# A change to a kernel

A Trainium2 kernel in Tile for eight cores. Each change is traced through the code before it is run; then its result is given, and at the end why.

## The inputs

From the reference program:

~~~python
kernel_name = 'mk_xattn_ffn_d1_seqx_r4_575066'
~~~

The reference program's inputs, by name, type and shape, before any split over the cores:

~~~text
x: bfloat16 [4, 1024, 256]
ctx_768: bfloat16 [4, 64, 192]
L0_xattn_Wq: bfloat16 [256, 256]
L0_xattn_bq: bfloat16 [256]
L0_xattn_Wk: bfloat16 [192, 256]
L0_xattn_bk: bfloat16 [256]
L0_xattn_Wv: bfloat16 [192, 256]
L0_xattn_bv: bfloat16 [256]
L0_xattn_Wo: bfloat16 [256, 256]
L0_xattn_bo: bfloat16 [256]
L0_ffn_gate_w: bfloat16 [8, 256]
L0_ffn_sh_gate: bfloat16 [512, 256]
L0_ffn_sh_up: bfloat16 [512, 256]
L0_ffn_sh_down: bfloat16 [256, 512]
L0_ffn_eg: bfloat16 [8, 512, 256]
L0_ffn_eu: bfloat16 [8, 512, 256]
L0_ffn_ed: bfloat16 [8, 256, 512]
~~~

## The kernel

This version passes the check below.

~~~python
import numpy as np
import ml_dtypes
import concourse.bass as bass
from concourse import mybir
from concourse.kernels.custom_comms.mesh import tile_mesh_allgather_device
BF = mybir.dt.bfloat16
F32 = mybir.dt.float32
ALU = mybir.AluOpType
ACT = mybir.ActivationFunctionType
AX = mybir.AxisListType
GROUPS = [list(range(8))]
EPS = 1e-5
CLAMP = 10000.0
def input_shard_spec():
    ab = ("core_a", "core_b")
    all3 = ("core_a", "core_b", "hbm")
    return {
        "x": (ab, "hbm", None),
        "ctx_768": (ab, None, None),
        "L0_ffn_eg": (all3, None, None),
        "L0_ffn_eu": (all3, None, None),
        "L0_ffn_ed": (all3, None, None),
    }
def _consts():
    c = np.zeros((128, 128 + 8 + 2 + 1024), np.float32)
    c[:, :128] = np.eye(128)
    p = np.arange(128)
    c[:, 128:136] = (p[:, None] // 16 == np.arange(8)[None, :])
    c[:, 136:138] = (p[:, None] // 64 == np.arange(2)[None, :])
    neg = np.zeros((16, 8, 128), np.float32)
    for hp in range(8):
        for q in range(128):
            neg[2 * hp + q // 64, hp, q] = -1.0
    c[:16, 138:] = neg.reshape(16, 1024)
    return c.astype(ml_dtypes.bfloat16)
def kernel(tc, ins, outs):
    nc = tc.nc
    out = outs[0]
    V, S, G, T, SY = nc.vector, nc.scalar, nc.gpsimd, nc.tensor, nc.sync
    x = ins["x"][0]
    ctx = ins["ctx_768"][0]
    with tc.sbuf_pool(name="w", bufs=1) as wp, tc.sbuf_pool(name="work", bufs=2) as kp, \
            tc.psum_pool(name="ps", bufs=1) as pp:
        def ps(name, bufs=6):
            return pp.tile([128, 512], F32, tag="mm", bufs=bufs, name=name)
        def pst(name):
            return pp.tile([128, 1024], BF, tag="tr", bufs=2, name=name)
        con = wp.tile([128, 1162], BF, name="con")
        ctab = nc.inline_tensor(_consts(), name="ctab")
        x_sb = wp.tile([128, 4, 256], BF, name="x_sb")
        SY.dma_start(out=x_sb[:], in_=x.rearrange("(p j) d -> p j d", j=4))
        S.dma_start(out=con[:], in_=ctab[:, :])
        ident = con[:, 0:128]
        mask8 = con[:, 128:136]
        mask2 = con[:, 136:138]
        negind = con[0:16, 138:1162].rearrange("p (h q) -> p h q", h=8)
        ctx2 = wp.tile([128, 192], BF, name="ctx2")
        S.dma_start(out=ctx2[0:64, :], in_=ctx)
        S.dma_start(out=ctx2[64:128, :], in_=ctx)
        weg = wp.tile([128, 4, 256], BF, name="weg")
        weu = wp.tile([128, 4, 256], BF, name="weu")
        wed = wp.tile([128, 2, 512], BF, name="wed")
        SY.dma_start(out=weg[:], in_=ins["L0_ffn_eg"][0].rearrange("(a p) d -> p a d", p=128))
        SY.dma_start(out=weu[:], in_=ins["L0_ffn_eu"][0].rearrange("(a p) d -> p a d", p=128))
        SY.dma_start(out=wed[:], in_=ins["L0_ffn_ed"][0].rearrange("(b p) h -> p b h", p=128))
        wq = wp.tile([128, 2, 256], BF, name="wq")
        S.dma_start(out=wq[:], in_=ins["L0_xattn_Wq"].rearrange("(b p) d -> p b d", p=128))
        wk = wp.tile([128, 2, 256], BF, name="wk")
        wv = wp.tile([128, 2, 256], BF, name="wv")
        for t, n in ((wk, "L0_xattn_Wk"), (wv, "L0_xattn_Wv")):
            S.dma_start(out=t[:, 0, :], in_=ins[n][0:128, :])
            S.dma_start(out=t[0:64, 1, :], in_=ins[n][128:192, :])
        wo = wp.tile([128, 2, 256], BF, name="wo")
        S.dma_start(out=wo[:], in_=ins["L0_xattn_Wo"].rearrange("(b p) d -> p b d", p=128))
        bqk = wp.tile([128, 4], BF, name="bqk")
        with nc.allow_non_contiguous_dma(reason="bias columns"):
            SY.dma_start(out=bqk[:, 0:2], in_=ins["L0_xattn_bq"].rearrange("(b p) -> p b", p=128))
            SY.dma_start(out=bqk[:, 2:4], in_=ins["L0_xattn_bk"].rearrange("(b p) -> p b", p=128))
        bvo = wp.tile([128, 2, 256], BF, name="bvo")
        SY.dma_start(out=bvo[:, 0, :], in_=ins["L0_xattn_bv"][:].unsqueeze(0).to_broadcast([128, 256]))
        SY.dma_start(out=bvo[:, 1, :], in_=ins["L0_xattn_bo"][:].unsqueeze(0).to_broadcast([128, 256]))
        gw = wp.tile([8, 256], BF, name="gw")
        SY.dma_start(out=gw[:], in_=ins["L0_ffn_gate_w"][:, :])
        sg = wp.tile([128, 4, 256], BF, name="sg")
        su = wp.tile([128, 4, 256], BF, name="su")
        sd = wp.tile([128, 2, 512], BF, name="sd")
        SY.dma_start(out=sg[:], in_=ins["L0_ffn_sh_gate"].rearrange("(a p) d -> p a d", p=128))
        SY.dma_start(out=su[:], in_=ins["L0_ffn_sh_up"].rearrange("(a p) d -> p a d", p=128))
        SY.dma_start(out=sd[:], in_=ins["L0_ffn_sh_down"].rearrange("(b p) h -> p b h", p=128))
        own = wp.tile([128, 3, 1024], BF, name="own")
        shw = wp.tile([128, 3, 1024], BF, name="shw")
        wall = wp.tile([128, 8, 3, 1024], BF, name="wall")
        def wtrans(dst, g_, u_, d_):
            for k, src in ((0, g_), (1, u_)):
                pt = pst("wt")
                for b in range(2):
                    for a in range(4):
                        o = b * 512 + a * 128
                        T.transpose(pt[:, o:o + 128], src[:, a, b * 128:(b + 1) * 128], ident)
                V.tensor_copy(dst[:, k, :], pt[:])
            pt = pst("wt")
            for a in range(4):
                for b in range(2):
                    o = a * 256 + b * 128
                    T.transpose(pt[:, o:o + 128], d_[:, b, a * 128:(a + 1) * 128], ident)
            S.copy(dst[:, 2, :], pt[:])
        wtrans(own, weg, weu, wed)
        tile_mesh_allgather_device(
            tc, wall[:].rearrange("p e k f -> p e (k f)"), own[:].rearrange("p k f -> p (k f)"),
            "R p f -> S p R f", replica_groups=GROUPS)
        epsc = wp.tile([128, 1], F32, name="epsc")
        G.memset(epsc[:], EPS)
        def layernorm_stats(src_tiles, name):
            st = kp.tile([128, 4, 6], F32, name=name + "st")
            mv = kp.tile([128, 4, 2], F32, name=name + "mv")
            rs = kp.tile([128, 4], F32, name=name + "rs")
            for j in range(4):
                V.bn_stats(st[:, j, :], src_tiles[:, j, :])
                V.bn_aggr(mv[:, j, :], st[:, j, :])
            S.activation(rs[:], mv[:, :, 1], ACT.Ln, bias=epsc[:])
            S.activation(rs[:], rs[:], ACT.Exp, scale=-0.5)
            return mv, rs
        mv, rs = layernorm_stats(x_sb, "l1")
        xn = wp.tile([128, 4, 256], BF, name="xn")
        for j in range(4):
            V.tensor_scalar(xn[:, j, :], x_sb[:, j, :], mv[:, j, 0:1], rs[:, j:j + 1],
                            ALU.subtract, ALU.mult)
        def transpose_act(src, name):
            dst = wp.tile([128, 2, 512], BF, name=name)
            pt = pst(name + "p")
            for b in range(2):
                for j in range(4):
                    o = b * 512 + j * 128
                    T.transpose(pt[:, o:o + 128], src[:, j, b * 128:(b + 1) * 128], ident)
            S.copy(dst[:].rearrange("p b t -> p (b t)"), pt[:])
            return dst
        xnT = transpose_act(xn, "xnT")
        ctxT = wp.tile([128, 2, 128], BF, name="ctxT")
        pt = pst("ctxp")
        T.transpose(pt[:, 0:128], ctx2[:, 0:128], ident)
        T.transpose(pt[0:64, 128:256], ctx2[:, 128:192], ident)
        V.tensor_copy(ctxT[:, 0, :], pt[:, 0:128])
        V.tensor_copy(ctxT[0:64, 1, :], pt[0:64, 128:256])
        kps = ps("kps")
        for b in range(2):
            T.matmul(kps[:, b * 64:(b + 1) * 64], wk[:, 0, b * 128:(b + 1) * 128], ctxT[:, 0, 0:64],
                     start=True, stop=False)
            T.matmul(kps[:, b * 64:(b + 1) * 64], wk[0:64, 1, b * 128:(b + 1) * 128], ctxT[0:64, 1, 0:64],
                     start=False, stop=True)
        kT = wp.tile([128, 2, 64], BF, name="kT")
        for b in range(2):
            V.tensor_scalar(kT[:, b, :], kps[:, b * 64:(b + 1) * 64], bqk[:, 2 + b:3 + b], None, ALU.add)
        KB = wp.tile([128, 2, 8, 64], BF, name="KB")
        for b in range(2):
            G.tensor_tensor(KB[:, b], kT[:, b, :].unsqueeze(1).to_broadcast([128, 8, 64]),
                            mask8.unsqueeze(2).to_broadcast([128, 8, 64]), ALU.mult)
        vps = ps("vps")
        T.matmul(vps[:, 0:256], ctxT[:, 0, :], wv[:, 0, :], start=True, stop=False)
        T.matmul(vps[:, 0:256], ctxT[0:64, 1, :], wv[0:64, 1, :], start=False, stop=True)
        v2 = wp.tile([128, 256], BF, name="v2")
        V.tensor_tensor(v2[:], vps[:, 0:256], bvo[:, 0, :], ALU.add)
        VB = wp.tile([128, 8, 2, 17], BF, name="VB")
        for h2 in range(2):
            G.tensor_scalar(VB[:, :, h2, 0:16], v2[:].rearrange("p (h t d) -> p h t d", h=8, t=2)[:, :, h2, :],
                            mask2[:, h2:h2 + 1], None, ALU.mult)
            G.tensor_copy(VB[:, :, h2, 16], mask2[:, h2:h2 + 1].to_broadcast([128, 8]))
        qT = wp.tile([128, 2, 512], BF, name="qT")
        for b in range(2):
            qp = ps("qp")
            for k in range(2):
                T.matmul(qp[:], wq[:, k, b * 128:(b + 1) * 128], xnT[:, k, :], start=(k == 0), stop=(k == 1))
            V.tensor_scalar(qT[:, b, :], qp[:], bqk[:, b:b + 1], 0.25, ALU.add, ALU.mult)
        mx = wp.tile([128, 4, 16], F32, name="mx")
        for j in range(4):
            for b in range(2):
                sp = ps("sp")
                T.matmul(sp[:], qT[:, b, j * 128:(j + 1) * 128], KB[:, b].rearrange("p h k -> p (h k)"),
                         start=True, stop=True)
                V.tensor_reduce(mx[:, j, b * 8:(b + 1) * 8], sp[:].rearrange("p (h k) -> p h k", h=8),
                                AX.X, ALU.max)
        mb = wp.tile([128, 4, 16], BF, name="mb")
        V.tensor_scalar(mb[:], mx[:], CLAMP, -CLAMP, ALU.min, ALU.max)
        mT = wp.tile([16, 512], BF, name="mT")
        pt = pst("mtp")
        for j in range(4):
            T.transpose(pt[0:16, j * 128:(j + 1) * 128], mb[:, j, :], ident)
        V.tensor_copy(mT[:], pt[0:16, 0:512])
        PT = wp.tile([128, 8, 512], BF, name="PT")
        for hp in range(8):
            b, i = hp // 4, hp % 4
            sp = ps("st")
            T.matmul(sp[:], KB[:, b].rearrange("p h k -> p (h k)")[:, i * 128:(i + 1) * 128], qT[:, b, :],
                     start=True, stop=True, skip_group_check=True)
            V.tensor_scalar(sp[:], sp[:], CLAMP, -CLAMP, ALU.min, ALU.max)
            T.matmul(sp[:], negind[:, hp, :], mT[:], start=False, stop=True, skip_group_check=True)
            S.activation(PT[:, hp, :], sp[:], ACT.Exp)
        xb = wp.tile([128, 4, 256], F32, name="xb")
        for j in range(4):
            G.tensor_tensor(xb[:, j, :], x_sb[:, j, :], bvo[:, 1, :], ALU.add)
        x1 = wp.tile([128, 4, 256], F32, name="x1")
        on = wp.tile([128, 4, 256], BF, name="on")
        for j in range(4):
            op = ps("op")
            ov = op[:, 0:272].rearrange("p (h c) -> p h c", c=17)
            for hp in range(8):
                T.matmul(op[:, hp * 34:(hp + 1) * 34], PT[:, hp, j * 128:(j + 1) * 128],
                         VB[:, hp].rearrange("p t d -> p (t d)"), start=True, stop=True)
            rc = kp.tile([128, 16], F32, name="rc")
            V.reciprocal(rc[:], ov[:, :, 16])
            V.tensor_tensor(on[:, j, :].rearrange("p (h d) -> p h d", d=16), ov[:, :, 0:16],
                            rc[:].unsqueeze(2).to_broadcast([128, 16, 16]), ALU.mult)
        oT = transpose_act(on, "oT")
        for j in range(4):
            ap_ = ps("ap_")
            for k in range(2):
                T.matmul(ap_[:, 0:256], oT[:, k, j * 128:(j + 1) * 128], wo[:, k, :], start=(k == 0), stop=(k == 1))
            V.tensor_tensor(x1[:, j, :], ap_[:, 0:256], xb[:, j, :], ALU.add)
        mv, rs = layernorm_stats(x1, "l2")
        x2 = wp.tile([128, 4, 256], F32, name="x2")
        x2h = wp.tile([128, 4, 256], BF, name="x2h")
        x2l = wp.tile([128, 4, 256], BF, name="x2l")
        for j in range(4):
            V.tensor_scalar(x2[:, j, :], x1[:, j, :], mv[:, j, 0:1], rs[:, j:j + 1], ALU.subtract, ALU.mult)
            S.copy(x2h[:, j, :], x2[:, j, :])
            G.tensor_tensor(x2l[:, j, :], x2[:, j, :], x2h[:, j, :], ALU.subtract)
        hT = transpose_act(x2h, "hT")
        lT = transpose_act(x2l, "lT")
        gwT = wp.tile([128, 2, 8], BF, name="gwT")
        pt = pst("gwp")
        for b in range(2):
            T.transpose(pt[:, b * 8:(b + 1) * 8], gw[:, b * 128:(b + 1) * 128], ident[0:8, 0:8])
        V.tensor_copy(gwT[:].rearrange("p b e -> p (b e)"), pt[:, 0:16])
        comb = wp.tile([128, 4, 8], F32, name="comb")
        lp = ps("lp")
        for j in range(4):
            n = 0
            for src in (hT, lT):
                for b in range(2):
                    T.matmul(lp[:, j * 8:(j + 1) * 8], src[:, b, j * 128:(j + 1) * 128], gwT[:, b, :],
                             start=(n == 0), stop=(n == 3))
                    n += 1
        lg = wp.tile([128, 4, 8], F32, name="lg")
        V.tensor_copy(lg[:].rearrange("p j e -> p (j e)"), lp[:, 0:32])
        m8 = wp.tile([128, 4, 8], F32, name="m8")
        for j in range(4):
            V.max(m8[:, j, :], lg[:, j, :])
        dl = wp.tile([128, 4, 8], F32, name="dl")
        V.tensor_tensor(dl[:], lg[:], m8[:, :, 0:1].to_broadcast([128, 4, 8]), ALU.subtract)
        S.activation(dl[:], dl[:], ACT.Exp)
        sel = wp.tile([128, 4, 8], F32, name="sel")
        V.tensor_tensor(sel[:], lg[:], m8[:, :, 1:2].to_broadcast([128, 4, 8]), ALU.is_ge)
        V.tensor_tensor(dl[:], dl[:], sel[:], ALU.mult)
        den = wp.tile([128, 4], F32, name="den")
        V.tensor_reduce(den[:], dl[:], AX.X, ALU.add)
        V.reciprocal(den[:], den[:])
        V.tensor_tensor(comb[:], dl[:], den[:].unsqueeze(2).to_broadcast([128, 4, 8]), ALU.mult)
        acc = x1
        for e in range(9):
            w_ = shw if e == 0 else wall[:, e - 1]
            if e == 0:
                wtrans(shw, sg, su, sd)
            hu = kp.tile([128, 4, 512], BF, name="hu")
            for a in range(4):
                gp = ps("gp")
                up = ps("up")
                for k, dst in ((0, gp), (1, up)):
                    for b in range(2):
                        o = b * 512 + a * 128
                        T.matmul(dst[:], w_[:, k, o:o + 128], hT[:, b, :], start=(b == 0), stop=(b == 1))
                si = kp.tile([128, 512], BF, name="si")
                S.activation(si[:], gp[:], ACT.Silu)
                V.tensor_tensor(hu[:, a, :], up[:], si[:], ALU.mult)
            for j in range(4):
                yp = ps("yp")
                for a in range(4):
                    T.matmul(yp[:, 0:256], hu[:, a, j * 128:(j + 1) * 128], w_[:, 2, a * 256:(a + 1) * 256],
                             start=(a == 0), stop=(a == 3))
                if e == 0:
                    V.tensor_tensor(acc[:, j, :], yp[:, 0:256], acc[:, j, :], ALU.add)
                else:
                    V.scalar_tensor_tensor(acc[:, j, :], yp[:, 0:256], comb[:, j, e - 1:e], acc[:, j, :],
                                           ALU.mult, ALU.add)
        ob = wp.tile([128, 1024], BF, name="ob")
        V.tensor_copy(ob[:], acc[:].rearrange("p j d -> p (j d)"))
        oall = wp.tile([128, 8, 1024], BF, name="oall")
        tile_mesh_allgather_device(tc, oall[:], ob[:], "R p f -> S p R f", replica_groups=GROUPS)
        SY.dma_start(out=out[:, :, :].flatten_outer_dims().rearrange("(r p j) d -> p r j d", r=8, p=128), in_=oall[:].rearrange("p r (j d) -> p r j d", j=4))
~~~

## The check

Each version is built for the chip and then run in the instruction-level simulator with its race detector on. The run must end, and the outputs must be finite and agree with the reference within bounds. A version can fail by a data race, a semaphore race, a deadlock, NaN or inf, wrong values, a read of memory that it has not written, or a refusal by the build. The simulator fills memory that was never written with NaN and refuses most reads of bytes that still belong to an earlier tile. Tile gives a tile its slot at its first write; tiles of one tag take their slots in the order in which the code first writes them, while other ready work may be reordered; a deadlock over slots is found when the kernel is built. The race detector takes semaphore waits and drains, with what follows from them, as order. Queue order serves between TensorE's matmuls and transposes, except in the row-tile case below; on another engine it does not order a compute instruction's write after an earlier compute instruction's read, whatever the distance. It also counts as data races, when nothing orders them, two engines on one PSUM bank and 32-partition quadrant, reads included; two matmuls from different row tiles of one tiling mode into one bank and quadrant; and two Pool instructions in which different Q7 cores both read or both write the same 16 partitions, the cores being counted from each operand's start partition. A wait on an engine's compute instruction covers its earlier compute instructions. Most reads of SBUF or PSUM bytes last written under another tensor's name are refused, padding included.

## Change 1, to the kernel above

~~~diff
--- before.py
+++ after.py
@@ -3,8 +3,14 @@
 import concourse.bass as bass
 from concourse import mybir
 from concourse.kernels.custom_comms.mesh import tile_mesh_allgather_device
+from concourse.libnrt import PhysicalAddress, get_dma_mask_from_physical, logical_to_physical_core_id
 BF = mybir.dt.bfloat16
 F32 = mybir.dt.float32
+F16 = mybir.dt.float16
+U16 = mybir.dt.uint16
+I32 = mybir.dt.int32
+NS = 960
+NENG = 2
 ALU = mybir.AluOpType
 ACT = mybir.ActivationFunctionType
 AX = mybir.AxisListType
@@ -32,25 +38,51 @@
         for q in range(128):
             neg[2 * hp + q // 64, hp, q] = -1.0
     c[:16, 138:] = neg.reshape(16, 1024)
-    return c.astype(ml_dtypes.bfloat16)
+    p2 = np.zeros((128, 128 + 128 + 8 + 2), np.float32)
+    p2[:, 0:128] = (p[:, None] < p[None, :])
+    p2[:, 128:256] = 1.0
+    p2[:, 256:264] = np.arange(8)
+    p2[:, 264] = p
+    p2[:, 265] = p + 128
+    return np.concatenate([c, p2], 1).astype(ml_dtypes.bfloat16)
+def _f32c():
+    c = np.zeros((128, 44), np.float32)
+    c[:, 0:3] = 64 * np.arange(1, 4)
+    c[:, 28:36] = 448 - 64 * np.arange(8)
+    c[:, 36:44] = 64 * np.arange(8)
+    c[:, 4:12] = 1
+    c[:, 12:28] = np.arange(16)
+    return c
 def kernel(tc, ins, outs):
     nc = tc.nc
     out = outs[0]
     V, S, G, T, SY = nc.vector, nc.scalar, nc.gpsimd, nc.tensor, nc.sync
+    pid = nc.sync.partition_id()
     x = ins["x"][0]
     ctx = ins["ctx_768"][0]
     with tc.sbuf_pool(name="w", bufs=1) as wp, tc.sbuf_pool(name="work", bufs=2) as kp, \
             tc.psum_pool(name="ps", bufs=1) as pp:
-        def ps(name, bufs=6):
+        def ps(name, bufs=5):
             return pp.tile([128, 512], F32, tag="mm", bufs=bufs, name=name)
         def pst(name):
             return pp.tile([128, 1024], BF, tag="tr", bufs=2, name=name)
-        con = wp.tile([128, 1162], BF, name="con")
+        con = wp.tile([128, 1428], BF, name="con")
         ctab = nc.inline_tensor(_consts(), name="ctab")
         x_sb = wp.tile([128, 4, 256], BF, name="x_sb")
         SY.dma_start(out=x_sb[:], in_=x.rearrange("(p j) d -> p j d", j=4))
         S.dma_start(out=con[:], in_=ctab[:, :])
         ident = con[:, 0:128]
+        ltri = con[:, 1162:1290]
+        ones = con[:, 1290:1418]
+        io8 = con[:, 1418:1426]
+        tokc = con[:, 1426:1428]
+        fctab = nc.inline_tensor(_f32c(), name="fctab")
+        ck = wp.tile([128, 44], F32, name="ck")
+        S.dma_start(out=ck[:], in_=fctab[:, :])
+        iotab = nc.inline_tensor(np.broadcast_to(np.arange(NS), (128, NS)).astype(np.float16), name="iotab")
+        iot = wp.tile([128, NS], F16, name="iot")
+        S.dma_start(out=iot[:], in_=iotab[:, :])
+        iofp = iot[:]
         mask8 = con[:, 128:136]
         mask2 = con[:, 136:138]
         negind = con[0:16, 138:1162].rearrange("p (h q) -> p h q", h=8)
@@ -198,7 +230,7 @@
         for j in range(4):
             G.tensor_tensor(xb[:, j, :], x_sb[:, j, :], bvo[:, 1, :], ALU.add)
         x1 = wp.tile([128, 4, 256], F32, name="x1")
-        on = wp.tile([128, 4, 256], BF, name="on")
+        on = xn
         for j in range(4):
             op = ps("op")
             ov = op[:, 0:272].rearrange("p (h c) -> p h c", c=17)
@@ -216,13 +248,13 @@
                 T.matmul(ap_[:, 0:256], oT[:, k, j * 128:(j + 1) * 128], wo[:, k, :], start=(k == 0), stop=(k == 1))
             V.tensor_tensor(x1[:, j, :], ap_[:, 0:256], xb[:, j, :], ALU.add)
         mv, rs = layernorm_stats(x1, "l2")
-        x2 = wp.tile([128, 4, 256], F32, name="x2")
         x2h = wp.tile([128, 4, 256], BF, name="x2h")
         x2l = wp.tile([128, 4, 256], BF, name="x2l")
         for j in range(4):
-            V.tensor_scalar(x2[:, j, :], x1[:, j, :], mv[:, j, 0:1], rs[:, j:j + 1], ALU.subtract, ALU.mult)
-            S.copy(x2h[:, j, :], x2[:, j, :])
-            G.tensor_tensor(x2l[:, j, :], x2[:, j, :], x2h[:, j, :], ALU.subtract)
+            x2 = kp.tile([128, 256], F32, name="x2")
+            V.tensor_scalar(x2[:], x1[:, j, :], mv[:, j, 0:1], rs[:, j:j + 1], ALU.subtract, ALU.mult)
+            S.copy(x2h[:, j, :], x2[:])
+            G.tensor_tensor(x2l[:, j, :], x2[:], x2h[:, j, :], ALU.subtract)
         hT = transpose_act(x2h, "hT")
         lT = transpose_act(x2l, "lT")
         gwT = wp.tile([128, 2, 8], BF, name="gwT")
@@ -230,58 +262,205 @@
         for b in range(2):
             T.transpose(pt[:, b * 8:(b + 1) * 8], gw[:, b * 128:(b + 1) * 128], ident[0:8, 0:8])
         V.tensor_copy(gwT[:].rearrange("p b e -> p (b e)"), pt[:, 0:16])
-        comb = wp.tile([128, 4, 8], F32, name="comb")
-        lp = ps("lp")
-        for j in range(4):
+        S.preload_act_table_set("silu_and_others")
+        oall = wp.tile([128, 8, 1024], BF, name="oall")
+        obs = wp.tile([128, 1024], BF, name="obs")
+        wtrans(shw, sg, su, sd)
+        def route(hh):
+            lp = ps("lp")
+            for j in range(2):
+                n = 0
+                for src in (hT, lT):
+                    for b in range(2):
+                        c = (2 * hh + j) * 128
+                        T.matmul(lp[:, j * 8:(j + 1) * 8], src[:, b, c:c + 128], gwT[:, b, :],
+                                 start=(n == 0), stop=(n == 3))
+                        n += 1
+            lg = kp.tile([128, 2, 8], F32, name="lg")
+            V.tensor_copy(lg[:].rearrange("p j e -> p (j e)"), lp[:, 0:16])
+            m8 = kp.tile([128, 2, 8], F32, name="m8")
+            ix = kp.tile([128, 2, 8], U16, name="ix")
+            for j in range(2):
+                V.max(m8[:, j, :], lg[:, j, :])
+                V.max_index(ix[:, j, :], m8[:, j, :], lg[:, j, :])
+            oh = kp.tile([128, 2, 2, 8], BF, name="oh")
+            for k in range(2):
+                V.tensor_tensor(oh[:, k], io8.unsqueeze(1).to_broadcast([128, 2, 8]),
+                                ix[:, :, k:k + 1].to_broadcast([128, 2, 8]), ALU.is_equal)
+            sel = kp.tile([128, 2, 8], BF, name="sel")
+            V.tensor_tensor(sel[:], oh[:, 0], oh[:, 1], ALU.add)
+            cn = ps("cn")
+            T.matmul(cn[:, 0:8], ltri, sel[:, 0, :], start=True, stop=True)
+            T.matmul(cn[:, 8:16], ltri, sel[:, 1, :], start=True, stop=False)
+            T.matmul(cn[:, 8:16], ones, sel[:, 0, :], start=False, stop=True)
+            T.matmul(cn[:, 16:24], ones, sel[:, 0, :], start=True, stop=False)
+            T.matmul(cn[:, 16:24], ones, sel[:, 1, :], start=False, stop=True)
+            nb4 = kp.tile([128, 8, 3], F32, name="nb4")
+            V.tensor_tensor(nb4[:], cn[:, 16:24].unsqueeze(2).to_broadcast([128, 8, 3]),
+                            ck[:, 0:3].unsqueeze(1).to_broadcast([128, 8, 3]), ALU.is_gt)
+            nb = kp.tile([128, 8], F32, name="nb")
+            V.tensor_reduce(nb[:], nb4[:], AX.X, ALU.add)
+            en = kp.tile([128, 8], F32, name="en")
+            V.tensor_tensor_scan(en[:], ck[:, 4:12], nb[:], 0.0, ALU.mult, ALU.add)
+            eb3 = kp.tile([1, 8, 7], F32, name="eb3")
+            V.tensor_tensor(eb3[:], en[0:1, 0:7].unsqueeze(1).to_broadcast([1, 8, 7]),
+                            ck[0:1, 12:20].unsqueeze(2).to_broadcast([1, 8, 7]), ALU.is_le)
+            eb = kp.tile([1, 8], I32, name="eb")
+            with nc.allow_low_precision(reason="small integers"):
+                V.tensor_reduce(eb[:], eb3[:], AX.X, ALU.add)
+            df = kp.tile([128, 8], F32, name="df")
+            V.tensor_tensor(df[:], en[:], nb[:], ALU.subtract)
+            V.scalar_tensor_tensor(df[:], df[:], 64.0, ck[:, 28:36], ALU.mult, ALU.add)
+            rk = cn[:, 0:16].rearrange("p (j e) -> p j e", j=2)
+            sl = kp.tile([128, 2, 8], F32, name="sl")
+            V.scalar_tensor_tensor(sl[:], rk, 64.0, df[:].unsqueeze(1).to_broadcast([128, 2, 8]), ALU.is_ge, ALU.mult)
+            V.tensor_tensor(sl[:], sl[:], rk, ALU.add)
+            V.tensor_tensor(sl[:], sl[:], ck[:, 36:44].unsqueeze(1).to_broadcast([128, 2, 8]), ALU.add)
+            pm = kp.tile([128, 2, 2, 8], F32, name="pm")
+            for k in range(2):
+                V.tensor_tensor(pm[:, k], oh[:, k], sl[:], ALU.mult)
+            pos = kp.tile([128, 2, 2], F32, name="pos")
+            V.tensor_reduce(pos[:], pm[:], AX.X, ALU.add)
+            P = kp.tile([128, 2, 2, NS], BF, name="P")
+            PP = kp.tile([128, 2, NS], BF, name="PP")
+            for j in range(2):
+                for k in range(2):
+                    V.tensor_scalar(P[:, k, j, :], iofp, pos[:, k, j:j + 1], None, ALU.is_equal)
+                V.tensor_tensor(PP[:, j, :], P[:, 0, j, :], P[:, 1, j, :], ALU.add)
+            wt = kp.tile([128, 2, 2, 3], BF, name="wt")
+            wf = kp.tile([128, 2, 2], F32, name="wf")
+            dl = kp.tile([128, 2], F32, name="dl")
+            V.tensor_tensor(dl[:], m8[:, :, 0], m8[:, :, 1], ALU.subtract)
+            S.activation(dl[:], dl[:], ACT.Tanh, scale=0.5)
+            V.tensor_scalar(wf[:, 0, :], dl[:], 0.5, 0.5, ALU.mult, ALU.add)
+            V.tensor_scalar(wf[:, 1, :], dl[:], -0.5, 0.5, ALU.mult, ALU.add)
+            V.tensor_copy(wt[:, :, :, 0], tokc.unsqueeze(1).to_broadcast([128, 2, 2]))
+            V.tensor_copy(wt[:, :, :, 1], wf[:])
+            V.tensor_tensor(wt[:, :, :, 2], wf[:], wt[:, :, :, 1], ALU.subtract)
+            return eb, P, PP, wt
+        def dispatch(hh, PP):
+            xg = kp.tile([128, 2, NS], BF, name="xg")
             n = 0
-            for src in (hT, lT):
-                for b in range(2):
-                    T.matmul(lp[:, j * 8:(j + 1) * 8], src[:, b, j * 128:(j + 1) * 128], gwT[:, b, :],
-                             start=(n == 0), stop=(n == 3))
-                    n += 1
-        lg = wp.tile([128, 4, 8], F32, name="lg")
-        V.tensor_copy(lg[:].rearrange("p j e -> p (j e)"), lp[:, 0:32])
-        m8 = wp.tile([128, 4, 8], F32, name="m8")
-        for j in range(4):
-            V.max(m8[:, j, :], lg[:, j, :])
-        dl = wp.tile([128, 4, 8], F32, name="dl")
-        V.tensor_tensor(dl[:], lg[:], m8[:, :, 0:1].to_broadcast([128, 4, 8]), ALU.subtract)
-        S.activation(dl[:], dl[:], ACT.Exp)
-        sel = wp.tile([128, 4, 8], F32, name="sel")
-        V.tensor_tensor(sel[:], lg[:], m8[:, :, 1:2].to_broadcast([128, 4, 8]), ALU.is_ge)
-        V.tensor_tensor(dl[:], dl[:], sel[:], ALU.mult)
-        den = wp.tile([128, 4], F32, name="den")
-        V.tensor_reduce(den[:], dl[:], AX.X, ALU.add)
-        V.reciprocal(den[:], den[:])
-        V.tensor_tensor(comb[:], dl[:], den[:].unsqueeze(2).to_broadcast([128, 4, 8]), ALU.mult)
-        acc = x1
-        for e in range(9):
-            w_ = shw if e == 0 else wall[:, e - 1]
-            if e == 0:
-                wtrans(shw, sg, su, sd)
-            hu = kp.tile([128, 4, 512], BF, name="hu")
-            for a in range(4):
+            for c in range(2):
+                for d in range(2):
+                    gp = ps("xgp")
+                    for j in range(2):
+                        T.matmul(gp[:, 0:480], x2h[:, 2 * hh + j, d * 128:(d + 1) * 128],
+                                 PP[:, j, c * 480:(c + 1) * 480], start=(j == 0), stop=(j == 1))
+                    if d == 0:
+                        S.copy(xg[:, d, c * 480:(c + 1) * 480], gp[:, 0:480])
+                    else:
+                        V.tensor_copy(xg[:, d, c * 480:(c + 1) * 480], gp[:, 0:480])
+            return xg
+        def slotinfo(P, wt):
+            si_ = ps("sli")
+            for pr in range(8):
+                m = 128 if pr < 7 else 64
+                n = 0
+                for j in range(2):
+                    for k in range(2):
+                        T.matmul(si_[0:m, pr * 4:pr * 4 + 3], P[:, k, j, pr * 128:pr * 128 + m],
+                                 wt[:, k, j, :], start=(n == 0), stop=(n == 3))
+                        n += 1
+            sv = kp.tile([128, 8, 4], F32, name="sv")
+            siv = si_[:, 0:32].rearrange("p (r c) -> p r c", c=4)
+            V.tensor_copy(sv[:, 0:7, 0:3], siv[:, 0:7, 0:3])
+            V.tensor_copy(sv[0:64, 7, 0:3], siv[0:64, 7, 0:3])
+            V.tensor_tensor(sv[:, 0:7, 3], sv[:, 0:7, 1], sv[:, 0:7, 2], ALU.add)
+            V.tensor_tensor(sv[0:64, 7, 3:4], sv[0:64, 7, 1:2], sv[0:64, 7, 2:3], ALU.add)
+            return sv
+        def shared(hh, acc):
+            hu = kp.tile([128, 4, 256], BF, name="hus")
+            for a2 in range(2):
                 gp = ps("gp")
                 up = ps("up")
                 for k, dst in ((0, gp), (1, up)):
-                    for b in range(2):
-                        o = b * 512 + a * 128
-                        T.matmul(dst[:], w_[:, k, o:o + 128], hT[:, b, :], start=(b == 0), stop=(b == 1))
+                    for a1 in range(2):
+                        a = a2 * 2 + a1
+                        for b in range(2):
+                            o = b * 512 + a * 128
+                            T.matmul(dst[:, a1 * 256:(a1 + 1) * 256], shw[:, k, o:o + 128],
+                                     hT[:, b, hh * 256:(hh + 1) * 256], start=(b == 0), stop=(b == 1))
                 si = kp.tile([128, 512], BF, name="si")
                 S.activation(si[:], gp[:], ACT.Silu)
-                V.tensor_tensor(hu[:, a, :], up[:], si[:], ALU.mult)
-            for j in range(4):
+                V.tensor_tensor(hu[:, a2 * 2:a2 * 2 + 2, :].rearrange("p a t -> p (a t)"), up[:], si[:], ALU.mult)
+            for j in range(2):
+                for a in range(4):
+                    T.matmul(acc[:, j * 256:(j + 1) * 256], hu[:, a, j * 128:(j + 1) * 128],
+                             shw[:, 2, a * 256:(a + 1) * 256], start=(j == 0 and a == 0), stop=False, skip_group_check=True)
+        def experts(hh, acc, eb, xg, sv):
+            _, evs = nc.values_load_multi_w_load_instructions(
+                eb[0:1, 0:8], engines=[mybir.EngineType.SP], min_val=0, max_val=7,
+                skip_runtime_bounds_check_because="sum of seven 0/1 terms")
+            wts = [wall[:, e] for e in range(8)]
+            for i in range(7):
+                wv_ = kp.tile([128, 3, 1024], BF, name="wov", bufs=3)
+                SY.dma_start(out=wv_[:].rearrange("p k f -> p (k f)"),
+                             in_=wall[:, bass.ds(evs[i], 1)].rearrange("p e k f -> p (e k f)"))
+                wts.append(wv_)
+            for pr in range(8):
+                m = 128 if pr < 7 else 64
+                gp = ps("gp")
+                up = ps("up")
+                gv = gp[:].rearrange("p (a s) -> p a s", a=4)
+                uv = up[:].rearrange("p (a s) -> p a s", a=4)
+                for q in range(m // 64):
+                    blk = pr * 2 + q
+                    for k, dst in ((0, gv), (1, uv)):
+                        for a in range(4):
+                            for b in range(2):
+                                o = b * 512 + a * 128
+                                T.matmul(dst[:, a, q * 64:(q + 1) * 64], wts[blk][:, k, o:o + 128],
+                                         xg[:, b, blk * 64:(blk + 1) * 64], start=(b == 0), stop=(b == 1))
+                hu = kp.tile([128, 4, 128], BF, name="hu")
+                si = kp.tile([128, 4, 128], BF, name="sie")
+                S.activation(si[:, :, 0:m], gv[:, :, 0:m], ACT.Silu)
+                V.tensor_tensor(hu[:, :, 0:m], uv[:, :, 0:m], si[:, :, 0:m], ALU.mult)
                 yp = ps("yp")
-                for a in range(4):
-                    T.matmul(yp[:, 0:256], hu[:, a, j * 128:(j + 1) * 128], w_[:, 2, a * 256:(a + 1) * 256],
-                             start=(a == 0), stop=(a == 3))
-                if e == 0:
-                    V.tensor_tensor(acc[:, j, :], yp[:, 0:256], acc[:, j, :], ALU.add)
-                else:
-                    V.scalar_tensor_tensor(acc[:, j, :], yp[:, 0:256], comb[:, j, e - 1:e], acc[:, j, :],
-                                           ALU.mult, ALU.add)
-        ob = wp.tile([128, 1024], BF, name="ob")
-        V.tensor_copy(ob[:], acc[:].rearrange("p j d -> p (j d)"))
-        oall = wp.tile([128, 8, 1024], BF, name="oall")
-        tile_mesh_allgather_device(tc, oall[:], ob[:], "R p f -> S p R f", replica_groups=GROUPS)
-        SY.dma_start(out=out[:, :, :].flatten_outer_dims().rearrange("(r p j) d -> p r j d", r=8, p=128), in_=oall[:].rearrange("p r (j d) -> p r j d", j=4))
+                for q in range(m // 64):
+                    for d in range(2):
+                        for a in range(4):
+                            o = a * 256 + d * 128
+                            T.matmul(yp[:, d * 128 + q * 64:d * 128 + (q + 1) * 64],
+                                     wts[pr * 2 + q][:, 2, o:o + 128],
+                                     hu[:, a, q * 64:(q + 1) * 64], start=(a == 0), stop=(a == 3))
+                yT = kp.tile([128, 2, 128], BF, name="yT")
+                V.tensor_copy(yT[:, :, 0:m], yp[:, 0:256].rearrange("p (d s) -> p d s", d=2)[:, :, 0:m])
+                yt = pst("yt")
+                for d in range(2):
+                    T.transpose(yt[0:m, d * 128:(d + 1) * 128], yT[:, d, 0:m], ident)
+                ys = kp.tile([128, 256], BF, name="ys")
+                S.activation(ys[0:m, :], yt[0:m, 0:256], ACT.Identity, scale=sv[0:m, pr, 3:4])
+                cm = kp.tile([128, 256], BF, name="cm")
+                V.tensor_scalar(cm[0:m, :], iofp[0:m, 0:256], sv[0:m, pr, 0:1], None, ALU.is_equal)
+                for j in range(2):
+                    T.matmul(acc[:, j * 256:(j + 1) * 256], cm[0:m, j * 128:(j + 1) * 128], ys[0:m, :],
+                             start=False, stop=(pr == 7), skip_group_check=True)
+        with tc.collective(replica_groups=GROUPS, shared_outs=[oall[:]], sems=2) as cc:
+            for hh in range(2):
+                acc = pp.tile([128, 512], F32, tag="acc", bufs=1, name="acc")
+                eb, P, PP, wt = route(hh)
+                shared(hh, acc)
+                xg = dispatch(hh, PP)
+                sv = slotinfo(P, wt)
+                experts(hh, acc, eb, xg, sv)
+                V.tensor_tensor(obs[:, hh * 512:(hh + 1) * 512], acc[:],
+                                x1[:, 2 * hh:2 * hh + 2, :].rearrange("p j d -> p (j d)"), ALU.add)
+                if True:
+                    for arm in tc.SwitchCoreId([mybir.EngineType.Pool], n=128):
+                        rank = arm.logical % 8
+                        ps_ = arm.pa.phys
+                        dst = logical_to_physical_core_id(arm.logical - rank, arm.node_id_4, trn_type="TRN2")
+                        free = get_dma_mask_from_physical(ps_, dst)
+                        mask = 0
+                        for e_ in [e_ for e_ in range(16) if free >> e_ & 1][:NENG]:
+                            mask |= 1 << e_
+                        pa = PhysicalAddress.from_phys(dst, node_id=arm.node_id_4)
+                        cc.remote_dma(oall[:, rank, hh * 512:(hh + 1) * 512], obs[:, hh * 512:(hh + 1) * 512],
+                                      remote_sem=cc.sems[hh], pid=pa.pnc, routing_id=pa.rid, dma_engine_mask=mask)
+                        if rank == 0:
+                            cc.wait_inc(cc.sems[hh], 8 * NENG, acquire=[oall[:]])
+                with tc.If(pid == 0):
+                    SY.dma_start(
+                        out=out[:, :, :].flatten_outer_dims().rearrange("(r p j) d -> p r j d", r=8, p=128)[:, :, 2 * hh:2 * hh + 2, :],
+                        in_=oall[:].rearrange("p r (j d) -> p r j d", j=4)[:, :, 2 * hh:2 * hh + 2, :])
~~~

### Trace

1. Hunks in order.
   - Header: new imports, F16/U16/I32, NS=960, NENG=2.
   - Constants: `con` widens to 1428 columns; new `ck` (44 F32) and `iot` (960 F16).
   - PSUM: `ps` goes from 6 to 5 buffers, plus a new tag `acc` with one.
   - `on = xn`; `x2` becomes a rotating [128,256] tile.
   - The dense nine-pass FFN becomes `route`, `shared`, `dispatch`, `slotinfo` and `experts`, run on two halves of 256 tokens.
   - The final all-gather becomes remote DMAs into rank 0's `oall`, with `sems[0]` and `sems[1]`, and an output DMA under `tc.If(pid == 0)`.

2. PSUM banks. `mm` takes 5, `tr` takes 2 (1024 bf16 = 2 KiB each), `acc` takes 1: exactly 8.

3. SBUF space, in bytes per partition padded to 32. Fixed pool:
   - `con` 2880, `x_sb` 2048, `ctx2` 384, expert weights 6144, four projections 4096, `bqk` 32, `bvo` 1024, `gw` 512: 17120.
   - Shared weights 6144, `own` 6144, `shw` 6144, `wall` 49152, `epsc` 32: 84736.
   - `xn`, `xnT` 4096, `ctxT` 512, `kT` 256, `KB` 2048, `v2` 512, `VB` 544, `qT` 2048, `mx` 256, `mb` 128, `mT` 1024, `PT` 8192: 104352.
   - `xb`, `x1` 8192, `oT` 2048, `x2h`, `x2l`, `hT`, `lT` 8192, `gwT` 32, `ck` 192, `iot` 1920, `oall` 16384, `obs` 2048: 143360.

   The work pool holds per buffer `P` 7680, `PP` 3840, `xg` 3840, `x2` 1024, `hus` 2048, `si`, `hu`, `sie` 3072, `yT`, `ys`, `cm` 1536 and small tiles of about 1536: 24576, doubled 49152. `wov` adds 3 × 6144 = 18432. The total is 210944 against about 208 KiB. It fits by about 2 KiB, if no helper reserves more, which is not printed.

4. `on = xn`: can the second use overwrite `xn` before `xnT` is made? The transposes read the same tile earlier in the code, so the write-after-read is a tracked dependency. The name is also the same. The rotating `x2` is read by ScalarE and Pool; its third trip waits for both readers of the first.

5. Slot arithmetic. `ltri` is p<q, so `cn[:,0:16]` gives the count of earlier tokens per expert, with the j=1 columns adding all of j=0. `nb` counts thresholds 64, 128, 192 below the total, hence overflow blocks. With 512 choices, the sum of ceil(n/64) over k nonempty experts is at most (512+63k)/64, so overflow is at most 8−k/64, that is 7. Base 8 plus 7 is 15 blocks, 960 slots = NS.
   For rank 64 of expert e, `sl` = 64 + 64e + 64·start + 448 − 64e = 512 + 64·start, the first row of block 8+start. For rank 63 it is 64e+63. Both are right. `eb` counts ends ≤ i, over seven experts, so it lies in 0 to 7 and matches the load bounds.

6. Exactness. `iot` holds 0..959 in fp16, exact below 2048; `pos` is F32. Token numbers 0..255 are exact in bf16. An unused slot gets token 0 and weight 0, and its `xg` column is zero, so it adds zero. The weight is sigmoid(m0−m1) through `0.5*tanh(0.5d)+0.5`, equal to the removed normalised exponentials; the hi/lo split retains most of its precision. `wt[:, k, j]` and `P[:, k, j]` index alike.

7. Operand legality. `rk` is the only PSUM input in its VectorE instructions, and `nb4` likewise has one; the Trainium skill's PSUM page allows at most one. Narrow bf16 results go to SBUF. No Pool instruction reads PSUM. `eb` is an int32 reduction under `allow_low_precision`; `sel` is an elementwise add, not a reduction.

8. Accumulation in `acc`. `start=(j == 0 and a == 0)` clears the bank's bits once over all 128 partitions. The j=1 columns then find clear bits and overwrite on their first matmul; later ones add. Could another `start=True` clear them midway? The other groups use `mm` or `tr` banks, so no. This is the idiom that the Trainium skill's PSUM page gives for two groups in one bank. In `gp`, each (q,a) group closes at b=1 before the next start, so clearing bits loses no open sum; `yp`, `cn` and `si_` close their groups likewise.

9. Row tiles. At pr=7, `cm[0:64]` contracts 64 rows into `acc` after 128-row matmuls. Is that a collision between row tiles of one mode? Only row position 0 of the 64-row size is used, so two different row tiles of one mode never meet.

10. Unwritten reads, last trip. m=64: `si_[0:64, 28:31]` is written, `sv[0:64,7,0:4]` is written and only that is read. `gv`, `si`, `hu`, `yT`, `yt`, `ys` and `cm` are cut to 64. `sv[:, :7, 3]` is formed before use. `xg` is complete from two pieces of 480. No stale piece is read.

11. `wov`, three slots. Loads i=0,1,2 serve blocks 8,9,10. Load 3 waits for block 8's readers at pr=4, which need blocks 8 and 9 only; pr=5 uses 10 and 11, and load 3 can finish once pr=4 is done. pr=6 takes 12, 13, freed by 9 and 10; pr=7 takes 14. SP waits meanwhile, and no TensorE work before pr=5 needs a later SP instruction. There is no cycle. `mm`: `gp`, `up`, `yp` per pair; `yp` needs only `hu` from its own pair, so five slots suffice. `acc` of half 1 waits for the VectorE add of half 0, whose inputs are all earlier.

12. Remote transfer. Each rank sends `obs` half hh to `oall[:, rank, ...]` at rank 0; eight senders times two engines gives 16, matching `8 * NENG`, provided each masked engine increments once and the free mask has two engines; the helper's body is not printed. Could half 1 satisfy half 0's wait? It uses `sems[1]`. Could half 1 overwrite bytes that rank 0 is still storing? It writes columns 512..1023 while the store reads 0..511. The reading DMA follows the acquire on `oall`, through Tile's dependency from Pool to SP.

13. Cross-core waits. Rank 0's Pool waits for all ranks, its SP then stores. Other ranks wait on nothing from rank 0's store, only on whatever readiness the collective sets up at entry. No loop appears. Ranks 1 to 7 neither read `oall` nor write `out`; whether the check takes `out` from rank 0 alone is not printed. Before, every core wrote the full result.

14. Layout. `acc[:, j*256...]` has token j·128+p, added to `x1[:, 2hh+j]`; the store takes `j` in 2hh..2hh+1. `hT` columns hh·256 and `x2h[:, 2hh+j]` select the same tokens.

15. Weighing. No fault follows from the printed lines. The leading uncertainties are the 2 KiB space margin, the helper's increment count, and the rank-0-only output. The riskiest new access is the store from `oall` after remote writes, closed by `cc.wait_inc(cc.sems[hh], 8 * NENG, acquire=[oall[:]])`. A pass is expected.

Verdict before the run: it passes the check (chance of passing: 75 in 100).

### Result

The version passed the check.

## Why change 1 passed

A near version deadlocked:

~~~text
concourse.bass_interp.DeadlockException: Deadlock detected!
 Core 6 deadlocked waiting for Sem102 (collective_1_88), sem=0 is_ge 16 in instruction I-8787
 Core 6 deadlocked waiting for Sem97 (barrier_Pool_Activation_PE_DVE_SP_release), sem=0 is_ge 1 in instruction I-8355
 Core 7 deadlocked
~~~

From that version to this one (the hunks that bear on the fault; 9 others are left out):

~~~diff
--- before.py
+++ after.py
@@ -56,4 +58,5 @@
     out = outs[0]
     V, S, G, T, SY = nc.vector, nc.scalar, nc.gpsimd, nc.tensor, nc.sync
+    pid = nc.sync.partition_id()
     x = ins["x"][0]
     ctx = ins["ctx_768"][0]
@@ -427,27 +437,30 @@
                     T.matmul(acc[:, j * 256:(j + 1) * 256], cm[0:m, j * 128:(j + 1) * 128], ys[0:m, :],
                              start=False, stop=(pr == 7), skip_group_check=True)
-        for hh in range(2):
-            acc = pp.tile([128, 512], F32, tag="acc", bufs=1, name="acc")
-            eb, P, PP, wt = route(hh)
-            shared(hh, acc)
-            xg = dispatch(hh, PP)
-            sv = slotinfo(P, wt)
-            experts(hh, acc, eb, xg, sv)
-            V.tensor_tensor(obs[:, hh * 512:(hh + 1) * 512], acc[:],
-                            x1[:, 2 * hh:2 * hh + 2, :].rearrange("p j d -> p (j d)"), ALU.add)
-            with tc.collective(replica_groups=GROUPS, shared_outs=[oall[:]], sems=1) as cc:
-                for arm in tc.SwitchCoreId([mybir.EngineType.Pool], n=128):
-                    rank = arm.logical % 8
-                    ps_ = arm.pa.phys
-                    dst = logical_to_physical_core_id(arm.logical - rank, arm.node_id_4, trn_type="TRN2")
-                    free = get_dma_mask_from_physical(ps_, dst)
-                    mask = 0
-                    for e_ in [e_ for e_ in range(16) if free >> e_ & 1][:NENG]:
-                        mask |= 1 << e_
-                    pa = PhysicalAddress.from_phys(dst, node_id=arm.node_id_4)
-                    cc.remote_dma(oall[:, rank, hh * 512:(hh + 1) * 512], obs[:, hh * 512:(hh + 1) * 512],
-                                  remote_sem=cc.sems[0], pid=pa.pnc, routing_id=pa.rid, dma_engine_mask=mask)
-                cc.wait_inc(cc.sems[0], 8 * NENG, acquire=[oall[:]])
-            SY.dma_start(
-                out=out[:, :, :].flatten_outer_dims().rearrange("(r p j) d -> p r j d", r=8, p=128)[:, :, 2 * hh:2 * hh + 2, :],
-                in_=oall[:].rearrange("p r (j d) -> p r j d", j=4)[:, :, 2 * hh:2 * hh + 2, :])
+        with tc.collective(replica_groups=GROUPS, shared_outs=[oall[:]], sems=2) as cc:
+            for hh in range(2):
+                acc = pp.tile([128, 512], F32, tag="acc", bufs=1, name="acc")
+                eb, P, PP, wt = route(hh)
+                shared(hh, acc)
+                xg = dispatch(hh, PP)
+                sv = slotinfo(P, wt)
+                experts(hh, acc, eb, xg, sv)
+                V.tensor_tensor(obs[:, hh * 512:(hh + 1) * 512], acc[:],
+                                x1[:, 2 * hh:2 * hh + 2, :].rearrange("p j d -> p (j d)"), ALU.add)
+                if True:
+                    for arm in tc.SwitchCoreId([mybir.EngineType.Pool], n=128):
+                        rank = arm.logical % 8
+                        ps_ = arm.pa.phys
+                        dst = logical_to_physical_core_id(arm.logical - rank, arm.node_id_4, trn_type="TRN2")
+                        free = get_dma_mask_from_physical(ps_, dst)
+                        mask = 0
+                        for e_ in [e_ for e_ in range(16) if free >> e_ & 1][:NENG]:
+                            mask |= 1 << e_
+                        pa = PhysicalAddress.from_phys(dst, node_id=arm.node_id_4)
+                        cc.remote_dma(oall[:, rank, hh * 512:(hh + 1) * 512], obs[:, hh * 512:(hh + 1) * 512],
+                                      remote_sem=cc.sems[hh], pid=pa.pnc, routing_id=pa.rid, dma_engine_mask=mask)
+                        if rank == 0:
+                            cc.wait_inc(cc.sems[hh], 8 * NENG, acquire=[oall[:]])
+                with tc.If(pid == 0):
+                    SY.dma_start(
+                        out=out[:, :, :].flatten_outer_dims().rearrange("(r p j) d -> p r j d", r=8, p=128)[:, :, 2 * hh:2 * hh + 2, :],
+                        in_=oall[:].rearrange("p r (j d) -> p r j d", j=4)[:, :, 2 * hh:2 * hh + 2, :])
~~~

The riskiest place is the new gather. Every rank pushes to one core only: `dst = logical_to_physical_core_id(arm.logical - rank, ...)` is rank 0, so the pushes raise only rank 0's `cc.sems[hh]`, by 8 senders × `NENG` = 16.

The near version called `cc.wait_inc(cc.sems[0], 8 * NENG, acquire=[oall[:]])` after the arms, on every core, followed by an unconditional store from `oall`. As called here, `wait_inc` itself executes nothing. It announces a count, which later accesses of `oall` wait for, as does the end of the kernel. On ranks 1 to 7 nobody supplies it. The message shows it on core 6, which waits with `sem=0 is_ge 16`. Its second wait, a barrier release at 0, is likely a consequence.

Here `if rank == 0:` puts the announcement in rank 0's arm. The join pads the other arms up to 16 locally, so their padded count needs no sender. `with tc.If(pid == 0):` keeps the other cores from reading `oall` rows that nobody wrote there. Each half has its own slot, `sems[hh]`. The rule, that an announced count must be supplied on each core that waits for it, comes from the tools' semantics and the message. Padding without the `tc.If` is not run.

On a chip. No chip run of this version is shown, and a pass in the simulator leaves that open.

The trace in hindsight. Steps 12 and 13 decided it: 16 increments at rank 0, and, past the readiness at entry, nothing remote in this gather for ranks 1 to 7 to wait for. Neither names `if rank == 0:` as the guard against an unmet count on the other seven cores, so the real risk is only partly closed.

Step 13 is false in "Rank 0's Pool waits for all ranks": as called here, `wait_inc` holds no engine; SP's later read of `oall` waits. Step 12's "through Tile's dependency from Pool to SP" is loose for the same reason: the read waits on the announced count.

The recounted sums hold: 143360 + 49152 + 18432 = 210944, about 1,900 bytes under about 212,800, and 15 blocks of 64. The pass settles the space margin, the two increments per sender and the rank-0 output, which rested on unprinted helpers or checks.

To carry over. When an all-to-all gather becomes a push to one core, check on each rank that every announced semaphore count has senders, and that the announcement and the read of the destination are confined to the receiving rank.
